# A change to a kernel

A Trainium2 kernel in raw Bass. Each change is traced through the code before it is run; then its result is given, and at the end why.

## The inputs

From the reference program:

~~~python
kernel_name = 'mk_early_fusion_embed_d1_tok_img512_r4_e080c5'
~~~

The reference program's inputs, by name, type and shape:

~~~text
x: float32 [16, 32, 32, 29]
x_txt: int32 [16, 77]
L0_tok_W: float32 [29, 128]
L0_txt_pos_table: float32 [512, 128]
L0_txt_nest_table: float32 [16, 128]
L0_txt_seg_table: float32 [8, 128]
L0_txt_W: float32 [384, 128]
L0_attn_kernel: float32 [24, 128, 64]
L0_attn_head_kernel: float32 [512, 128]
L0_ffn_ln_scale: float32 [128]
L0_ffn_ln_bias: float32 [128]
L0_ffn_shared_in_w: float32 [512, 128]
L0_ffn_shared_out_w: float32 [128, 256]
L0_ffn_shared_out_b: float32 [128]
L0_ffn_expert_in_w: float32 [512, 128]
L0_ffn_expert_out_weight: float32 [8, 128, 256]
L0_ffn_expert_out_bias: float32 [8, 128]
L0_ffn_group_gate_w: float32 [2, 128]
L0_ffn_expert_gate_w: float32 [8, 128]
L0_ffn_group_bias: float32 [2]
L0_ffn_expert_bias: float32 [8]
~~~

## The kernel

This version passes the check below. Parts that the changes do not touch are left out, as marked.

~~~python
from contextlib import ExitStack
import numpy as np
import concourse.bass as bass
from concourse import mybir
from concourse.alu_op_type import AluOpType as ALU
F32 = mybir.dt.float32
F32R = mybir.dt.float32r
I32 = mybir.dt.int32
ACT = mybir.ActivationFunctionType
AX = mybir.AxisListType
P = 128
B, HW, F = 16, 1024, 29
TXT = 77
T = HW + TXT
TP = T + 1
IMG = HW // P
NT = IMG + 1
TW = NT * P
D = 128
H, DH = 8, 64
PAIRS = H // 2
CHUNK = 368
CHUNKS = [(0, CHUNK), (CHUNK, CHUNK), (2 * CHUNK, TP - 2 * CHUNK)]
NC = len(CHUNKS)
STEPS = NC * NT
ALL = PAIRS * STEPS
GW = 3 * P
E, EG, HID = 8, 4, 256
KC = HID // P
EPS = 1e-5
NEST, SEG = 16, 8
LANES = 3
NP = 2
def rows(t):
    return P if t < IMG else TXT
def queries(j):
    return P if j < IMG else TP - IMG * P
def plan(attn, post, prep):
    at = [[] for _ in range(ALL)]
    if attn:
        for q in range(PAIRS * NC - 1):
            at[NT * (q + 1) + 2].append(("sum", q))
        for j in range(NT):
            at[j].append(("v", j))
    if post:
        at[1].append(("sum", PAIRS * NC - 1))
        for g in range(3):
            at[5 + g].append(("proj", g))
            at[15 + g].append(("turn2", g))
        at[19].append(("gate",))
        at[24].append(("count",))
        units = []
        for c in range(3):
            units += [("up", c, path, k, half) for path in range(2) for k in range(KC) for half in range(2)]
            units += [("pause",)] * 2
            units += [("shared", c)] + [("expert", 3 * c + j, g) for j in range(3) for g in range(2)]
        first, last = 25, 78
        for n, u in enumerate(units):
            if u != ("pause",):
                at[first + n * (last - first) // len(units)].append(u)
    if prep:
        at[56].append(("turnx",))
        at[57].append(("embed", 0))
        at[58].append(("embed", 1))
        for g in range(3):
            at[68 + g].append(("turn1", g))
    for p in range(PAIRS):
        if (attn and p < PAIRS - 1) or (prep and p == PAIRS - 1):
            nxt = (p + 1) % PAIRS
            qk = [("qk", nxt, what, c) for what in ("k", "q") for c in range(NC)]
            for n, u in enumerate(qk):
                at[STEPS * p + n // 2].append(u)
            mx = [("max", nxt, i, j, c) for i in range(2) for j in range(NT) for c in range(NC)]
            first, last = 3, 24
            for n, u in enumerate(mx):
                at[STEPS * p + first + n * (last - first) // len(mx)].append(u)
            at[STEPS * p + 25].append(("maxrow", nxt))
    return at
class Segment:
    def __init__(self, attn, post, prep, before):
        self.attn, self.post, self.prep = attn, post, prep
        self.at = plan(attn, post, prep)
        self.before = before
        self.uses = [0] * LANES
        self.bank, self.order = {}, {}
        n = 0
        for units in self.at:
            for u in units:
                k = n % LANES
                self.bank[u] = k
                self.uses[k] += 1
                self.order[u] = self.uses[k]
                n += 1
    def after(self, times):
        return [b + times * u for b, u in zip(self.before, self.uses)]
    def value(self, it, u):
        k = self.bank[u]
        return it * self.uses[k] + self.before[k] + self.order[u]
def fusion_kernel(nc, x, x_txt, tok_w, pos, nest, seg, txt_w, attn_w, head_w, ln_scale, ln_bias,
                  sh_in, sh_out, sh_out_b, ex_in, ex_out, ex_out_b, group_w, expert_w,
                  group_b, expert_b, pe_table, out):
    ctx = ExitStack()
    text_dram = nc.dram_tensor("text_rows", (B, TXT, D), F32, kind="Internal").ap()
    resid_dram = nc.dram_tensor("resid_rows", (B, P, NT * D), F32, kind="Internal").ap()
    def sb(stack, name, shape, dt=F32):
        return stack.enter_context(nc.sbuf_tensor(name, shape, dt))
    def sem(name):
        return ctx.enter_context(nc.semaphore(name))
    scores = ctx.enter_context(nc.psum_tensor("scores", [P, 2, 2, 512], F32))
    o_ps = ctx.enter_context(nc.psum_tensor("o_ps", [P, 512], F32))
    work = ctx.enter_context(nc.psum_tensor("work", [P, LANES, 512], F32))
# ... lines 112 to 139 left out
    with ExitStack() as tmp:
# ... lines 141 to 167 left out
        N_ZEROED = 4
        @block.gpsimd
        def _(pool):
            nc.gpsimd.memset(ident[:], 0.0).then_inc(s_pool, 1)
            pool.wait_ge(s_pool, 1)
            nc.gpsimd.affine_select(out=ident[:], in_=ident[:], compare_op=ALU.not_equal, fill=1.0,
                                    base=0, pattern=[[-1, P]], channel_multiplier=1).then_inc(s_pool, 1)
            nc.gpsimd.iota(iota_e[:], pattern=[[1, NEST]], base=0, channel_multiplier=0,
                           allow_small_or_imprecise_dtypes=True).then_inc(s_pool, 1)
# ... lines 177 to 209 left out
        NG = len(groups)
        @block.tensor
        def _(pe):
            pe.wait_ge(raw_loaded, 16 * 28)
            pe.wait_ge(s_pool, 2)
            nc.tensor.transpose(work[:, 0, 0:2 + E], gates_raw[:], ident[0:2 + E, 0:2 + E])
            nc.tensor.transpose(work[:, 0, 16:16 + TXT], pos_raw[:], ident[0:TXT, 0:TXT])
            nc.tensor.transpose(work[:, 0, 128:128 + NEST + SEG], tab_raw[:],
                                ident[0:NEST + SEG, 0:NEST + SEG]).then_inc(s_turned, 1)
            pe.wait_ge(s_dve, 1)
            nc.tensor.transpose(work[0:TXT, 1, 0:B], idx[:, 0, :], ident[0:B, 0:B])
            nc.tensor.transpose(work[0:TXT, 1, B:2 * B], idx[:, 1, :], ident[0:B, 0:B]).then_inc(s_turned, 1)
            pe.wait_ge(s_taken, 1)
            nc.tensor.matmul(work[0:TXT, 2, 0:D], pos_t[:], txt_wr[:, 0, :], start=True, stop=True)
            nc.tensor.matmul(work[0:NEST + SEG, 2, D:2 * D], tabs_n[:], txt_wr[:, 1, :], start=True, stop=False)
            nc.tensor.matmul(work[0:NEST + SEG, 2, D:2 * D], tabs_s[:], txt_wr[:, 2, :],
                             start=False, stop=True).then_inc(s_turned, 1)
            pe.wait_ge(s_taken, 3)
            for g in range(4):
                for i in range(4):
                    last = nc.tensor.transpose(scores[0:NEST + SEG, g // 2, g % 2, i * TXT:(i + 1) * TXT],
                                               onehot[:, 4 * g + i, :], ident[0:TXT, 0:TXT])
                last.then_inc(s_turned, 1)
            for g in range(4):
                pe.wait_ge(s_taken, 4 + g)
                for i in range(4):
                    last = nc.tensor.matmul(scores[0:TXT, g // 2, g % 2, i * D:(i + 1) * D],
                                            hot_t[:, 4 * g + i, :], rows24[:], start=True, stop=True)
                last.then_inc(s_turned, 1)
            for g, group in enumerate(groups):
                if g >= LANES:
                    pe.wait_ge(s_taken, 8 + g - LANES)
                for i, (src, _) in enumerate(group):
                    last = nc.tensor.transpose(work[:, g % LANES, i * P:(i + 1) * P], src, ident[:])
                last.then_inc(s_turned, 1)
        @block.scalar
        def _(act):
            act.wait_ge(raw_loaded, 16 * 28)
            v = attn_raw[:].rearrange("p (h w) n -> p w h n", w=3)
            nc.scalar.copy(wqk_hi[:, 0], v[:, 0])
            nc.scalar.copy(wqk_hi[:, 1], v[:, 1])
            nc.scalar.copy(wv_hi[:].rearrange("p (h n) -> p h n", h=H), v[:, 2]).then_inc(s_hi, 1)
        @block.vector
        def _(dve):
# ... lines 254 to 258 left out
            chain = s_chain
            def then(ins):
                done[0] += 1
                ins.then_inc(chain, 1)
                dve.wait_ge(chain, done[0])
            dve.wait_ge(loaded, 16)
# ... lines 265 to 293 left out
            for w, (a, n) in enumerate(((0, NEST), (NEST, SEG))):
                last = nc.vector.tensor_tensor(onehot[:, :, a:a + n],
                                               idx_t[:, w, :].unsqueeze(2).broadcast_to((TXT, B, n)),
                                               iota_e[:, 0:n].unsqueeze(1).broadcast_to((TXT, B, n)), ALU.is_equal)
            last.then_inc(s_taken, 1)
            dve.wait_ge(s_turned, 3)
            then(nc.vector.tensor_copy(base[:], work[0:TXT, 2, 0:D]))
# ... lines 301 to 305 left out
            for g in range(4):
# ... lines 307 to 310 left out
                if g == 3:
                    ins.then_inc(s_text, 1)
            for g, group in enumerate(groups):
                dve.wait_ge(s_turned, 12 + g)
# ... lines 315 to 321 left out
                for i in range(len(group)):
# ... lines 323 to 331 left out
                    if i < len(group) - 1:
                        then(ins)
                ins.then_inc(s_taken, 1)
            dve.wait_ge(s_hi, 1)
            v = attn_raw[:].rearrange("p (h w) n -> p w h n", w=3)
# ... lines 337 to 353 left out
    h_in = sb(ctx, "h_in", [P, NT, D])
    h_out = sb(ctx, "h_out", [P, NT, D])
# ... lines 356 to 359 left out
    flat_hi = sb(ctx, "flat_hi", [P, 2, GW], F32R)
    flat_lo = sb(ctx, "flat_lo", [P, 2, GW], F32R)
    hid = sb(ctx, "hid", [P, 2, KC, GW])
    hid_hi = sb(ctx, "hid_hi", [P, KC, GW], F32R)
    hid_lo = sb(ctx, "hid_lo", [P, KC, GW], F32R)
    stats = sb(ctx, "stats", [P, NT, 6])
    mean2 = [sb(ctx, f"mean2_{n}", [P, NT]) for n in range(2)]
    mdiff = sb(ctx, "mdiff", [P, NT])
    msq = sb(ctx, "msq", [P, NT])
    var = [sb(ctx, f"var_{n}", [P, NT]) for n in range(2)]
    minus_half = sb(ctx, "minus_half", [P, NT])
    rstd = [sb(ctx, f"rstd_{n}", [P, NT]) for n in range(2)]
    shift = [sb(ctx, f"shift_{n}", [P, NT]) for n in range(2)]
# ... lines 373 to 400 left out
    rstd_ready = [sem(f"rstd_ready{n}") for n in range(2)]
    shift_ready = [sem(f"shift_ready{n}") for n in range(2)]
    norm_ready = [sem(f"norm_ready{n}") for n in range(2)]
    flat_split = sem("flat_split")
# ... lines 405 to 407 left out
    tanh_ready = sem("tanh_ready")
# ... lines 409 to 412 left out
    first = Segment(True, False, True, pro.after(1))
    loop = Segment(True, True, True, first.after(1))
    last = Segment(True, True, False, loop.after(B - 2))
    epi = Segment(False, True, False, last.after(1))
    def wait(eng, s, v):
        if not isinstance(v, int) or v > 0:
            eng.wait_ge(s, v)
    def wait_filled(eng, seg, it, u):
        wait(eng, filled[seg.bank[u]], seg.value(it, u))
    def wait_drained(eng, seg, it, *units):
        for k in range(LANES):
            of_bank = [u for u in units if seg.bank[u] == k]
            if of_bank:
                wait(eng, drained[k], seg.value(it, max(of_bank, key=seg.order.get)))
    def wait_bank(eng, seg, it, u, *needed):
        wait(eng, drained[seg.bank[u]], seg.value(it, u) - 1)
        wait_drained(eng, seg, it, *[n for n in needed if seg.bank[n] != seg.bank[u]])
    def run(eng, step):
        def iteration(seg, it, b):
            for s in range(ALL):
                step(seg, it, b, s)
        iteration(pro, 0, -1)
        iteration(first, 0, 0)
        with eng.Fori(1, B - 1) as b:
            iteration(loop, b - 1, b)
        iteration(last, 0, B - 1)
        iteration(epi, 0, B)
    def cut(s):
        return s // STEPS, s % STEPS // NT, s % NT
    def summed(s):
        return (NT - 1) * (s // NT) + max(s % NT, 1)
    block = ctx.enter_context(nc.Block())
    @block.tensor
    def _(pe):
# ... lines 447 to 460 left out
        def unit(seg, it, b, u):
            k, kind = seg.bank[u], u[0]
            w = work[:, k, :]
            wait_bank(pe, seg, it, u, *needs(u))
            if kind == "v":
                j = u[1]
# ... lines 467 to 481 left out
            elif kind == "maxrow":
                pe.wait_ge(max_ready, PAIRS * b + (u[1] - 1) % PAIRS + 2)
                mm = nc.tensor.transpose(w[0:2 * NT, 0:P], neg_max[:], ident[:])
            elif kind == "sum":
                q = u[1]
                bb = b - 1 if q == PAIRS * NC - 1 else b
                pe.wait_ge(sums_done, (NT - 1) * (PAIRS * NC * bb + q + 1))
                cw = CHUNKS[q % NC][1]
                for i in range(2):
# ... lines 491 to 499 left out
            elif kind in ("turn1", "turn2"):
                g, n = u[1], int(kind == "turn2")
                item = b - 1 if n else b + 1
                pe.wait_ge(norm_ready[n], NT * item + 3 * g + 3)
                for j in range(3):
                    mm = nc.tensor.transpose(w[:, j * P:(j + 1) * P],
# ... lines 506 to 510 left out
            elif kind == "count":
                pe.wait_ge(counted, b)
                for g in range(3):
                    mm = nc.tensor.transpose(w[:, g * P:(g + 1) * P],
                                             counts[:, 4 * g:4 * g + 4, :].rearrange("p a n -> p (a n)"), ident[:])
            elif kind == "up":
                _, c, path, k2, half = u
                pe.wait_ge(flat_split, 3 * (b - 1) + c + 1)
                m = 2 * half + k2
                for n, (wt, y) in enumerate(((up_hi, flat_hi), (up_hi, flat_lo), (up_lo, flat_hi))):
# ... lines 521 to 532 left out
            elif kind == "expert":
                _, t, g = u
                pe.wait_ge(hid_split, 3 * KC * (b - 1) + KC * (t // 3 + 1))
                cols = slice(t % 3 * P, (t % 3 + 1) * P)
                ops = [(k2, h, wt) for k2 in range(KC)
                       for h, wt in ((hid_hi, down_hi), (hid_lo, down_hi), (hid_hi, down_lo))]
                for n, (k2, h, wt) in enumerate(ops):
                    mm = nc.tensor.matmul(w, h[:, k2, cols], wt[:, k2, g * EG * D:(g + 1) * EG * D],
                                          start=(n == 0), stop=(n == len(ops) - 1))
            elif kind == "turnx":
                pe.wait_ge(x_loaded, 16 * (b + 2))
                for g in range(2):
                    mm = nc.tensor.transpose(w[:, g * P:(g + 1) * P],
                                             counts[:, 4 * g:4 * g + 4, :].rearrange("p a n -> p (a n)"), ident[:])
            elif kind == "embed":
                g = u[1]
                mm = nc.tensor.matmul(w, x_t[:, g * P:(g + 1) * P], tok_blocks[:].rearrange("p a n -> p (a n)"),
                                      start=True, stop=True)
            mm.then_inc(filled[k], 1)
        def score(seg, b, s):
            p, c, t = cut(s)
            if s % STEPS == 0:
                pe.wait_ge(max_loaded, 64 * (PAIRS * b + p + 1))
            wait(pe, probs_ready, ALL * b + s - 1)
            c0, cw = CHUNKS[c]
            n = rows(t)
            for i in range(2):
                o = scores[0:n, s % 2, i, 0:cw]
                nc.tensor.matmul(o, k_a[p % 2][i][:, t * P:t * P + n], q_a[p % 2][i][:, c0:c0 + cw],
                                 start=True, stop=False)
                mm = nc.tensor.matmul(o, k_b[p % 2][i][:, t * P:t * P + n], q_b[p % 2][i][:, c0:c0 + cw],
                                      start=False, stop=True)
            mm.then_inc(scores_ready, 1)
        def weigh(seg, it, b, s):
            p, c, t = cut(s)
            pe.wait_ge(probs_ready, ALL * b + s + 1)
            if s < NT:
                wait_drained(pe, seg, it, ("v", t))
            if t == 0:
                wait(pe, heads_out, PAIRS * NC * b + s // NT)
            cw, n = CHUNKS[c][1], rows(t)
            for i in range(2):
                h = 2 * p + i
                mm = nc.tensor.matmul(o_ps[64 * i:64 * i + 64, 0:cw], values[0:n, t, h * DH:(h + 1) * DH],
                                      probs[0:n, s % NP, i, 0:cw], start=(t == 0), stop=(t == NT - 1))
            mm.then_inc(probs_used, 1)
        def step(seg, it, b, s):
            if seg.attn:
                score(seg, b, s)
                if s > 0:
                    weigh(seg, it, b, s - 1)
            for u in seg.at[s]:
                unit(seg, it, b, u)
            if seg.attn and s == ALL - 1:
                weigh(seg, it, b, s)
        pe.wait_ge(prepared, 1)
        run(pe, step)
    @block.scalar
    def _(act):
        def unit(seg, it, b, u):
            k, kind = seg.bank[u], u[0]
            w = work[:, k, :]
            if kind not in ("v", "qk", "turn1", "turn2", "count", "up", "turnx") or (kind == "up" and u[4]):
                return
            wait_filled(act, seg, it, u)
            if kind == "v":
                wait(act, probs_used, ALL * b)
                nc.scalar.copy(values[:, u[1], :], w).then_inc(drained[k], 1)
            elif kind == "qk":
                _, p, what, c = u
                c0, cw = CHUNKS[c]
                for i in range(2):
                    src = w[64 * i:64 * i + 64, 0:cw]
                    a, z = (k_a, k_a) if what == "k" else (q_a, q_b)
                    nc.scalar.copy(a[p % 2][i][0:64, c0:c0 + cw], src)
                    o = 64 if what == "k" else 0
                    ins = nc.scalar.copy(z[p % 2][i][o:o + 64, c0:c0 + cw], src)
                ins.then_inc(qk_hi, 1)
            elif kind == "turn1":
                g = u[1]
                nc.scalar.copy(yt_hi[:, g * GW:(g + 1) * GW], w[:, 0:GW]).then_inc(yt_hi_ready, 1)
            elif kind == "turn2":
                g = u[1]
                nc.scalar.activation(normed[:, g * GW:(g + 1) * GW], w[:, 0:GW], ACT.Identity,
                                     bias=ln_cols[:, 1:2], scale=ln_cols[:, 0:1]).then_inc(drained[k], 1)
            elif kind == "count":
                nc.scalar.copy(counts_t[:], w[:, 0:3 * P]).then_inc(drained[k], 1)
            elif kind == "turnx":
                nc.scalar.copy(x_t, w[:, 0:2 * P]).then_inc(drained[k], 1)
            elif kind == "up":
                _, c, path, k2, half = u
                nc.scalar.activation(hid[:, path, k2, :], w[:, 0:GW], ACT.Tanh, scale=0.5).then_inc(tanh_ready, 1)
        def normalise(n, item, src):
            act.wait_ge(shift_ready[n], item + 1)
            for j in range(NT):
                nc.scalar.activation(normed[:, j * D:(j + 1) * D], src[:, j, :], ACT.Identity,
                                     bias=shift[n][:, j:j + 1], scale=rstd[n][:, j:j + 1]).then_inc(norm_ready[n], 1)
        def heads(seg, it, b, q):
            act.wait_ge(probs_used, ALL * b + NT * (q + 1))
            if q == 0 and seg.post:
                wait_filled(act, seg, it, ("proj", 2))
            c0, cw = CHUNKS[q % NC]
            nc.scalar.copy(heads_t[:, q // NC, c0:c0 + cw], o_ps[:, 0:cw]).then_inc(heads_out, 1)
        def step(seg, it, b, s):
            if seg.attn:
                p, c, t = cut(s)
                act.wait_ge(scores_ready, ALL * b + s + 1)
                wait(act, probs_used, ALL * b + s - NP + 1)
                if not isinstance(b, int) or b > 0 or s >= NP:
                    wait(act, sums_done, (NT - 1) * PAIRS * NC * b + summed(s - NP))
                cw, n = CHUNKS[c][1], rows(t)
                nc.scalar.activation(probs[0:n, s % NP, :, 0:cw], scores[0:n, s % 2, :, 0:cw], ACT.Exp,
                                     scale=DH ** -0.5).then_inc(probs_ready, 1)
                if t == 0 and s > 0:
                    heads(seg, it, b, s // NT - 1)
            if seg.post and s == 11:
                normalise(1, b - 1, h_out)
            if seg.prep and s == 63:
                normalise(0, b + 1, h_in)
            if seg.post and s == 20:
                act.wait_ge(sel_ready, b)
                nc.scalar.activation(e_exp[:], e_sel[:], ACT.Exp).then_inc(sel_exp, 1)
            for u in seg.at[s]:
                unit(seg, it, b, u)
            if seg.attn and s == ALL - 1:
                heads(seg, it, b, PAIRS * NC - 1)
# ... lines 659 to 661 left out
    def _(dve):
        done = [0]
        def then(ins):
            done[0] += 1
            ins.then_inc(s_chain, 1)
            dve.wait_ge(s_chain, done[0])
        def unit(seg, it, b, u):
# ... lines 669 to 673 left out
            if kind == "qk":
# ... lines 675 to 678 left out
                for i in range(2):
# ... lines 680 to 683 left out
                    else:
                        ins = nc.vector.tensor_tensor(q_a[p % 2][i][64:128, c0:c0 + cw], src,
                                                      q_b[p % 2][i][0:64, c0:c0 + cw], ALU.subtract)
                ins.then_inc(drained[k], 1)
            elif kind == "max":
                _, p, i, j, c = u
                n = queries(j)
                keys = min(CHUNKS[c][1], T - CHUNKS[c][0])
                nc.vector.tensor_reduce(part_max[0:n, i * NT + j, c:c + 1], w[0:n, 0:keys], AX.X,
                                        ALU.max).then_inc(drained[k], 1)
                if (i, j, c) == (1, NT - 1, NC - 1):
                    wait_drained(dve, seg, it, u)
                    nc.vector.tensor_reduce(neg_max[:], part_max[:], AX.X, ALU.max, negate=True).then_inc(max_ready, 1)
            elif kind == "maxrow":
                wait(dve, max_loaded, 64 * (PAIRS * b + (u[1] - 1) % PAIRS + 1))
                nc.vector.tensor_copy(max_rows[:], w[0:2 * NT, 0:P]).then_inc(drained[k], 1)
            elif kind == "sum":
# ... lines 701 to 705 left out
                o = heads_t[:, q // NC, c0:c0 + cw]
                nc.vector.tensor_tensor(o, w[:, 0:cw], o, ALU.mult).then_inc(drained[k], 1)
            elif kind == "proj":
                g = u[1]
                dve.wait_ge(resid_loaded, 16 * b)
                o = h_out[:, 3 * g:3 * g + 3, :].rearrange("p a n -> p (a n)")
                nc.vector.tensor_tensor(o, w[:, 0:GW], o, ALU.add).then_inc(drained[k], 1)
            elif kind == "turn1":
                g = u[1]
                dve.wait_ge(yt_hi_ready, 3 * (b + 1) + g + 1)
                cols = slice(g * GW, (g + 1) * GW)
                nc.vector.tensor_tensor(yt_lo[:, cols], w[:, 0:GW], yt_hi[:, cols], ALU.subtract).then_inc(drained[k], 1)
            elif kind == "gate":
                nc.vector.tensor_tensor(logits[:], w[:, 0:NT * (2 + E)].rearrange("p (a n) -> p a n", a=NT),
                                        gate_b[:].unsqueeze(1).broadcast_to((P, NT, 2 + E)),
                                        ALU.add).then_inc(drained[k], 1)
                wait_drained(dve, seg, it, u)
                choose()
            elif kind == "up":
                _, c, path, k2, half = u
                o = hid[:, path, k2, :]
                if half == 0:
                    dve.wait_ge(tanh_ready, 12 * (b - 1) + 4 * c + 2 * path + k2 + 1)
                    nc.vector.scalar_tensor_tensor(out=o, in0=o, scalar=1.0, in1=w[:, 0:GW], op0=ALU.add,
                                                   op1=ALU.mult).then_inc(drained[k], 1)
                else:
                    wait_drained(dve, seg, it, ("up", c, path, k2, 0))
                    nc.vector.scalar_tensor_tensor(out=o, in0=o, scalar=0.5, in1=w[:, 0:GW], op0=ALU.mult,
                                                   op1=ALU.mult).then_inc(drained[k], 1)
                    if path == 1:
                        wait_drained(dve, seg, it, u)
                        then(nc.vector.tensor_copy(hid_hi[:, k2, :], o))
                        nc.vector.tensor_tensor(hid_lo[:, k2, :], o, hid_hi[:, k2, :],
                                                ALU.subtract).then_inc(hid_split, 1)
                if u == ("up", 0, 1, 1, 1):
                    split_flat(seg, it, 2)
            elif kind == "shared":
                c = u[1]
                o = h_out[:, 3 * c:3 * c + 3, :].rearrange("p a n -> p (a n)")
                nc.vector.tensor_tensor(o, w[:, 0:GW], o, ALU.add).then_inc(drained[k], 1)
            elif kind == "expert":
                _, t, g = u
                wait_drained(dve, seg, it, ("expert", t, 0) if g else ("shared", t // 3))
                o = h_out[:, t, :]
                for e in range(EG):
# ... lines 751 to 753 left out
                    if e < EG - 1:
                        then(ins)
                ins.then_inc(drained[k], 1)
            elif kind == "embed":
                g = u[1]
                wait(dve, seeded, 32 * (b + 2))
                o = h_in[:, 4 * g:4 * g + 4, :].rearrange("p a n -> p (a n)")
                nc.vector.tensor_tensor(o, w, o, ALU.add).then_inc(drained[k], 1)
        def split_flat(seg, it, c):
            wait_drained(dve, seg, it, ("turn2", c))
            src = normed[:, c * GW:(c + 1) * GW]
            then(nc.vector.tensor_copy(flat_hi[:, c % 2, :], src))
            nc.vector.tensor_tensor(flat_lo[:, c % 2, :], src, flat_hi[:, c % 2, :], ALU.subtract).then_inc(flat_split, 1)
        def statistics(n, src):
            for j in range(NT):
                ins = nc.vector.bn_stats(stats[:, j, :], src[:, j, :])
            then(ins)
            nc.vector.tensor_tensor(mean2[n][:], stats[:, :, 1], stats[:, :, 4], ALU.add)
            nc.vector.tensor_tensor(msq[:], stats[:, :, 2], stats[:, :, 5], ALU.add)
            then(nc.vector.tensor_tensor(mdiff[:], stats[:, :, 1], stats[:, :, 4], ALU.subtract))
            then(nc.vector.scalar_tensor_tensor(out=mdiff[:], in0=mdiff[:], scalar=0.25, in1=mdiff[:],
                                                op0=ALU.mult, op1=ALU.mult))
            ins = nc.vector.scalar_tensor_tensor(out=var[n][:], in0=msq[:], scalar=1.0 / D, in1=mdiff[:],
                                                 op0=ALU.mult, op1=ALU.add)
            then(ins)
            scale, eps = (1.0 + EPS, EPS * EPS) if n else (1.0, EPS)
            nc.vector.tensor_scalar(var[n][:], var[n][:], scale, eps, ALU.mult, ALU.add).then_inc(var_ready[n], 1)
        def shifts(n, item):
            dve.wait_ge(rstd_ready[n], item + 1)
            nc.vector.scalar_tensor_tensor(out=shift[n][:], in0=mean2[n][:], scalar=-0.5, in1=rstd[n][:],
                                           op0=ALU.mult, op1=ALU.mult).then_inc(shift_ready[n], 1)
        def choose():
            nc.vector.tensor_tensor(g_on[:, 0, :], logits[:, :, 0], logits[:, :, 1], ALU.is_ge)
            then(nc.vector.tensor_tensor(g_on[:, 1, :], logits[:, :, 1], logits[:, :, 0], ALU.is_gt))
            for g, o in ((0, e_tmp), (1, e_sel)):
                ins = nc.vector.tensor_tensor(o[:], logits[:, :, 2 + g * EG:2 + (g + 1) * EG],
                                              g_on[:, g, :].unsqueeze(2).broadcast_to((P, NT, EG)), ALU.mult)
            then(ins)
            then(nc.vector.tensor_tensor(e_sel[:], e_sel[:], e_tmp[:], ALU.add))
            then(nc.vector.tensor_reduce(e_max[:], e_sel[:], AX.X, ALU.max))
            for d in (1, 2, 3):
                nc.vector.tensor_tensor(beats[:, d - 1, :, 0:EG - d], e_sel[:, :, d:], e_sel[:, :, 0:EG - d], ALU.is_gt)
            then(nc.vector.tensor_copy(rank[:], four[:].unsqueeze(1).broadcast_to((P, NT, EG))))
            nc.vector.tensor_tensor(e_sel[:], e_sel[:], e_max[:].unsqueeze(2).broadcast_to((P, NT, EG)),
                                    ALU.subtract).then_inc(sel_ready, 1)
            for d in (1, 2, 3):
                m = beats[:, d - 1, :, 0:EG - d]
                then(nc.vector.tensor_tensor(rank[:, :, 0:EG - d], rank[:, :, 0:EG - d], m, ALU.add))
                then(nc.vector.tensor_tensor(rank[:, :, d:], rank[:, :, d:], m, ALU.subtract))
            then(nc.vector.tensor_scalar(rank[:], rank[:], 1.5, None, ALU.is_lt))
        def weights(b):
            for g in range(2):
                nc.vector.tensor_tensor(counts[:, 0:NT, g * EG:(g + 1) * EG], rank[:],
                                        g_on[:, g, :].unsqueeze(2).broadcast_to((P, NT, EG)), ALU.mult)
            nc.vector.memset(counts[:, 0:NT, E:E + 1], 1.0).then_inc(counted, 1)
            dve.wait_ge(sel_exp, b)
            nc.vector.tensor_tensor(e_tmp[:], e_exp[:], rank[:], ALU.mult)
            then(nc.vector.tensor_reduce(den[:, 0, :], e_exp[:], AX.X, ALU.add))
            then(nc.vector.tensor_reduce(den[:, 1, :], e_tmp[:], AX.X, ALU.add))
            then(nc.vector.scalar_tensor_tensor(out=den[:, 0, :], in0=den[:, 0, :], scalar=1e-8, in1=den[:, 1, :],
                                                op0=ALU.mult, op1=ALU.add))
            then(nc.vector.reciprocal(den[:, 1, :], den[:, 0, :]))
            then(nc.vector.tensor_tensor(e_tmp[:], e_tmp[:], den[:, 1, :].unsqueeze(2).broadcast_to((P, NT, EG)),
                                         ALU.mult))
            for g in range(2):
                ins = nc.vector.tensor_tensor(comb[:, :, g * EG:(g + 1) * EG], e_tmp[:],
                                              g_on[:, g, :].unsqueeze(2).broadcast_to((P, NT, EG)), ALU.mult)
            then(ins)
        def step(seg, it, b, s):
            if s == 0:
                if done[0]:
                    nc.vector.sem_clear(s_chain)
                done[0] = 0
            for u in seg.at[s]:
                unit(seg, it, b, u)
            if seg.post:
                if s == 8:
                    wait_drained(dve, seg, it, *[("proj", g) for g in range(3)])
                    statistics(1, h_out)
                if s == 10:
                    shifts(1, b - 1)
                if s in (16, 17):
                    split_flat(seg, it, s - 16)
                if s == 21:
                    weights(b)
            if seg.prep:
                if s == 59:
                    wait_drained(dve, seg, it, ("embed", 1))
                    statistics(0, h_in)
                if s == 62:
                    shifts(0, b + 1)
        nc.vector.sem_clear(s_chain)
        for r in range(2):
            for i in range(2):
                nc.vector.memset(q_b[r][i][64:128, :].bitcast(F32), 0.0)
                then(nc.vector.memset(k_b[r][i][64:128, :].bitcast(F32), 0.0))
                nc.vector.memset(k_b[r][i][64:65, :].bitcast(F32), 1.0)
# ... lines 851 to 860 left out
        run(dve, step)
    @block.gpsimd
    def _(pool):
        def root(n, item):
            pool.wait_ge(var_ready[n], item + 1)
            nc.gpsimd.tensor_tensor(rstd[n][:], var[n][:], minus_half[:], ALU.pow).then_inc(rstd_ready[n], 1)
        def step(seg, it, b, s):
            if seg.post and s == 9:
                root(1, b - 1)
            if seg.prep and s == 60:
                root(0, b + 1)
            if not seg.attn:
                return
            p, c, t = cut(s)
            if t == 0:
                return
            q = s // NT
            cw, n = CHUNKS[c][1], rows(t)
            pool.wait_ge(probs_ready, ALL * b + s + 1)
            acc = sums[0:n, q % 2, :, 0:cw]
            if t == 1:
                nc.gpsimd.tensor_tensor(acc, probs[:, (s - 1) % NP, :, 0:cw], probs[:, s % NP, :, 0:cw],
                                        ALU.add).then_inc(sums_done, 1)
            else:
                pool.wait_ge(sums_done, (NT - 1) * (PAIRS * NC * b + q) + t - 1)
                nc.gpsimd.tensor_tensor(acc, acc, probs[0:n, s % NP, :, 0:cw], ALU.add).then_inc(sums_done, 1)
        pool.wait_ge(prepared, 1)
        run(pool, step)
    @block.sync
    def _(sp):
        def wait_then(sem_wait, *args):
            sem_wait(*args)
            sp.sem_inc(sp_passed, 1)
        x_rows = x.rearrange("b h w f -> b (h w) f").rearrange("b (p j) f -> b p j f", j=IMG)
        out_img = out[:, 0:HW, :].rearrange("b (p j) d -> b p j d", j=IMG)
        def seed(n):
            sp.dma_start(h_in[:, 0:IMG, :], pe_table.rearrange("(p j) d -> p j d", j=IMG)).then_inc(seeded, 16)
            sp.dma_start(h_in[0:TXT, IMG, :], text_dram[n]).then_inc(seeded, 16)
        def step(seg, it, b, s):
            if seg.post and s == 0:
                wait_then(sp.wait_ge, resid_stored, 16 * b)
                sp.dma_start(h_out[:].rearrange("p a n -> p (a n)"), resid_dram[b - 1]).then_inc(resid_loaded, 16)
            if seg.prep and s == 30:
                if seg.post:
                    wait_then(wait_drained, sp, seg, it, ("count",))
                sp.dma_start(counts[:, 0:IMG, 0:F], x_rows[b + 1]).then_inc(x_loaded, 16)
                wait_then(wait, sp, norm_ready[0], NT * (b + 1))
                seed(b + 1)
            if seg.prep and s == 62:
                wait_then(wait_drained, sp, seg, it, ("embed", 1))
                sp.dma_start(resid_dram[b + 1], h_in[:].rearrange("p a n -> p (a n)")).then_inc(resid_stored, 16)
                wait_then(sp.wait_ge, resid_stored, 16 * (b + 2))
            for u in seg.at[s]:
                if u[0] == "maxrow":
                    wait_then(wait_drained, sp, seg, it, u)
                    for i in range(2):
                        row = q_b[u[1] % 2][i][64:65, :].bitcast(F32)
                        r = i * NT
                        sp.dma_start(row[:, 0:HW].rearrange("p (a n) -> p a n", a=IMG),
                                     max_rows[r:r + IMG, :].bitcast(F32)).then_inc(max_loaded, 16)
                        sp.dma_start(row[:, HW:TP], max_rows[r + IMG:r + NT, 0:TP - HW].bitcast(F32)).then_inc(max_loaded, 16)
            if seg.post and s == 80:
                wait_then(wait_drained, sp, seg, it, ("expert", NT - 1, 1))
                sp.dma_start(out_img[b - 1], h_out[:, 0:IMG, :]).then_inc(out_stored, 16)
                sp.dma_start(out[b - 1, HW:T, :], h_out[0:TXT, IMG, :]).then_inc(out_stored, 16)
                wait_then(sp.wait_ge, out_stored, 32 * b)
        sp.wait_ge(prepared, 1)
        run(sp, step)
    ctx.close()
_INS = ['x', 'x_txt', 'L0_tok_W', 'L0_txt_pos_table', 'L0_txt_nest_table', 'L0_txt_seg_table', 'L0_txt_W',
# ... lines 931 to 934 left out
def position_table():
    position = np.arange(HW, dtype=np.float32)[:, None]
    div_term = np.exp(np.arange(0, D, 2, dtype=np.float32) * np.float32(-np.log(10000.0) / D))
    table = np.zeros((HW, D), dtype=np.float32)
    table[:, 0::2] = np.sin(position * div_term)
    table[:, 1::2] = np.cos(position * div_term)
    return table
def kernel(**inputs):
# ... lines 943 to 946 left out
    for name in _INS + ["pe_table"]:
        a = np.ascontiguousarray(inputs[name] if name in inputs else position_table())
        arrays[f"in_{name}_dram"] = a
        args.append(nc.dram_tensor(f"in_{name}_dram", a.shape, mybir.dt.from_np(a.dtype), kind="ExternalInput").ap())
    args.append(nc.dram_tensor("out_0_dram", (B, T, D), F32, kind="ExternalOutput").ap())
# ... lines 952 to 955 left out
~~~

## The check

Each version is built for the chip and then run in the instruction-level simulator with its race detector on. The run must end, and the outputs must be finite and agree with the reference within bounds. A version can fail by a data race, a semaphore race, a deadlock, NaN or inf, wrong values, a read of memory that it has not written, or a refusal by the build. The simulator fills memory that was never written with NaN and refuses most reads of bytes that still belong to an earlier tile. The race detector takes semaphore waits and drains, with what follows from them, as order. Queue order serves between TensorE's matmuls and transposes, except in the row-tile case below; on another engine it does not order a compute instruction's write after an earlier compute instruction's read, whatever the distance. It also counts as data races, when nothing orders them, two engines on one PSUM bank and 32-partition quadrant, reads included; two matmuls from different row tiles of one tiling mode into one bank and quadrant; and two Pool instructions in which different Q7 cores both read or both write the same 16 partitions, the cores being counted from each operand's start partition. A wait on an engine's compute instruction covers its earlier compute instructions. Most reads of SBUF or PSUM bytes last written under another tensor's name are refused, padding included.

## Change 1, to the kernel above

~~~diff
--- before.py
+++ after.py
@@ -31,50 +31,84 @@
 NEST, SEG = 16, 8
 LANES = 3
 NP = 2
+PROJ, STATS, TURN, GATE, WEIGHTS = 3, 9, 13, 17, 20
+EMBED = 58
+MAXROW = 22
+STORE = 102
+PAUSE = ("pause",)
 def rows(t):
     return P if t < IMG else TXT
 def queries(j):
     return P if j < IMG else TP - IMG * P
+LOAD = {"v": (65, 0, 50), "qk": (48, 95, 130), "max": (16, 50, 0), "maxrow": (10, 50, 0), "sum": (65, 290, 0),
+        "proj": (264, 55, 0), "turn1": (30, 50, 50), "turn2": (30, 0, 50), "gate": (60, 180, 0),
+        "count": (30, 0, 50), "up": (48, 60, 20), "upx": (48, 160, 0), "shared": (200, 50, 0),
+        "expert": (135, 130, 0), "turnx": (20, 0, 40), "embed": (90, 70, 0)}
+STEP = (130, 0, 70)
+def load(u):
+    return LOAD["upx" if u[0] == "up" and u[2:] == (1, u[3], 1) else u[0]]
 def plan(attn, post, prep):
     at = [[] for _ in range(ALL)]
+    used = [list(STEP) if attn else [0, 0, 0] for _ in range(ALL)]
+    def put(s, u):
+        at[s].append(u)
+        used[s] = [a + b for a, b in zip(used[s], load(u))]
+    def fill(units, first, last):
+        def place(level):
+            s, trial, places = first, [list(x) for x in used], []
+            for u in units:
+                if u == PAUSE:
+                    s += 1
+                    continue
+                while s <= last:
+                    new = [a + b for a, b in zip(trial[s], load(u))]
+                    if max(new) <= level or trial[s] == list(STEP):
+                        break
+                    s += 1
+                if s > last:
+                    return None
+                trial[s] = new
+                places.append((s, u))
+            return places
+        level = min(max(x) for x in used)
+        while place(level) is None:
+            level += 5
+        for s, u in place(level):
+            put(s, u)
     if attn:
+        for j in range(NT):
+            put(j, ("v", j))
         for q in range(PAIRS * NC - 1):
-            at[NT * (q + 1) + 2].append(("sum", q))
-        for j in range(NT):
-            at[j].append(("v", j))
+            put(NT * (q + 1) + 2, ("sum", q))
     if post:
-        at[1].append(("sum", PAIRS * NC - 1))
+        put(1, ("sum", PAIRS * NC - 1))
         for g in range(3):
-            at[5 + g].append(("proj", g))
-            at[15 + g].append(("turn2", g))
-        at[19].append(("gate",))
-        at[24].append(("count",))
-        units = []
-        for c in range(3):
-            units += [("up", c, path, k, half) for path in range(2) for k in range(KC) for half in range(2)]
-            units += [("pause",)] * 2
-            units += [("shared", c)] + [("expert", 3 * c + j, g) for j in range(3) for g in range(2)]
-        first, last = 25, 78
-        for n, u in enumerate(units):
-            if u != ("pause",):
-                at[first + n * (last - first) // len(units)].append(u)
+            put(PROJ + 2 * g, ("proj", g))
+            put(TURN + g, ("turn2", g))
+        put(GATE, ("gate",))
+        used[GATE + 1][1] += 200
+        used[WEIGHTS][1] += 200
+        put(WEIGHTS + 2, ("count",))
     if prep:
-        at[56].append(("turnx",))
-        at[57].append(("embed", 0))
-        at[58].append(("embed", 1))
+        put(EMBED, ("turnx",))
+        for g in range(2):
+            put(EMBED + 1 + g, ("embed", g))
+        used[EMBED + 3][1] += 300
         for g in range(3):
-            at[68 + g].append(("turn1", g))
+            put(EMBED + 8 + g, ("turn1", g))
     for p in range(PAIRS):
         if (attn and p < PAIRS - 1) or (prep and p == PAIRS - 1):
             nxt = (p + 1) % PAIRS
-            qk = [("qk", nxt, what, c) for what in ("k", "q") for c in range(NC)]
-            for n, u in enumerate(qk):
-                at[STEPS * p + n // 2].append(u)
-            mx = [("max", nxt, i, j, c) for i in range(2) for j in range(NT) for c in range(NC)]
-            first, last = 3, 24
-            for n, u in enumerate(mx):
-                at[STEPS * p + first + n * (last - first) // len(mx)].append(u)
-            at[STEPS * p + 25].append(("maxrow", nxt))
+            units = [("qk", nxt, what, c) for what in ("k", "q") for c in range(NC)]
+            units += [("max", nxt, i, j, c) for i in range(2) for j in range(NT) for c in range(NC)]
+            fill(units, STEPS * p, STEPS * p + MAXROW - 1)
+            put(STEPS * p + MAXROW, ("maxrow", nxt))
+    if post:
+        units = []
+        for c in range(3):
+            units += [("up", c, path, k, half) for path in (1, 0) for k in range(KC) for half in range(2)]
+            units += [PAUSE, ("shared", c)] + [("expert", 3 * c + j, g) for j in range(3) for g in range(2)]
+        fill(units, WEIGHTS + 3, STORE - 2)
     return at
 class Segment:
     def __init__(self, attn, post, prep, before):
@@ -363,7 +397,8 @@
     hid_hi = sb(ctx, "hid_hi", [P, KC, GW], F32R)
     hid_lo = sb(ctx, "hid_lo", [P, KC, GW], F32R)
     stats = sb(ctx, "stats", [P, NT, 6])
-    mean2 = [sb(ctx, f"mean2_{n}", [P, NT]) for n in range(2)]
+    mean2 = sb(ctx, "mean2", [P, NT])
+    neg_mean = [sb(ctx, f"neg_mean{n}", [P, NT]) for n in range(2)]
     mdiff = sb(ctx, "mdiff", [P, NT])
     msq = sb(ctx, "msq", [P, NT])
     var = [sb(ctx, f"var_{n}", [P, NT]) for n in range(2)]
@@ -541,6 +576,8 @@
                                           start=(n == 0), stop=(n == len(ops) - 1))
             elif kind == "turnx":
                 pe.wait_ge(x_loaded, 16 * (b + 2))
+                if seg.post:
+                    pe.wait_ge(flat_split, 3 * b)
                 for g in range(2):
                     mm = nc.tensor.transpose(w[:, g * P:(g + 1) * P],
                                              counts[:, 4 * g:4 * g + 4, :].rearrange("p a n -> p (a n)"), ident[:])
@@ -577,11 +614,16 @@
                                       probs[0:n, s % NP, i, 0:cw], start=(t == 0), stop=(t == NT - 1))
             mm.then_inc(probs_used, 1)
         def step(seg, it, b, s):
+            units = seg.at[s]
             if seg.attn:
                 score(seg, b, s)
                 if s > 0:
+                    early = len(units) // 2 if s % NT else 0
+                    for u in units[:early]:
+                        unit(seg, it, b, u)
+                    units = units[early:]
                     weigh(seg, it, b, s - 1)
-            for u in seg.at[s]:
+            for u in units:
                 unit(seg, it, b, u)
             if seg.attn and s == ALL - 1:
                 weigh(seg, it, b, s)
@@ -622,9 +664,9 @@
             elif kind == "up":
                 _, c, path, k2, half = u
                 nc.scalar.activation(hid[:, path, k2, :], w[:, 0:GW], ACT.Tanh, scale=0.5).then_inc(tanh_ready, 1)
-        def normalise(n, item, src):
+        def normalise(n, item, src, g):
             act.wait_ge(shift_ready[n], item + 1)
-            for j in range(NT):
+            for j in range(3 * g, 3 * g + 3):
                 nc.scalar.activation(normed[:, j * D:(j + 1) * D], src[:, j, :], ACT.Identity,
                                      bias=shift[n][:, j:j + 1], scale=rstd[n][:, j:j + 1]).then_inc(norm_ready[n], 1)
         def heads(seg, it, b, q):
@@ -645,11 +687,11 @@
                                      scale=DH ** -0.5).then_inc(probs_ready, 1)
                 if t == 0 and s > 0:
                     heads(seg, it, b, s // NT - 1)
-            if seg.post and s == 11:
-                normalise(1, b - 1, h_out)
-            if seg.prep and s == 63:
-                normalise(0, b + 1, h_in)
-            if seg.post and s == 20:
+            if seg.post and TURN - 2 <= s <= TURN:
+                normalise(1, b - 1, h_out, s - TURN + 2)
+            if seg.prep and EMBED + 5 <= s <= EMBED + 7:
+                normalise(0, b + 1, h_in, s - EMBED - 5)
+            if seg.post and s == GATE + 2:
                 act.wait_ge(sel_ready, b)
                 nc.scalar.activation(e_exp[:], e_sel[:], ACT.Exp).then_inc(sel_exp, 1)
             for u in seg.at[s]:
@@ -720,7 +762,7 @@
                                         gate_b[:].unsqueeze(1).broadcast_to((P, NT, 2 + E)),
                                         ALU.add).then_inc(drained[k], 1)
                 wait_drained(dve, seg, it, u)
-                choose()
+                choose_group()
             elif kind == "up":
                 _, c, path, k2, half = u
                 o = hid[:, path, k2, :]
@@ -737,7 +779,7 @@
                         then(nc.vector.tensor_copy(hid_hi[:, k2, :], o))
                         nc.vector.tensor_tensor(hid_lo[:, k2, :], o, hid_hi[:, k2, :],
                                                 ALU.subtract).then_inc(hid_split, 1)
-                if u == ("up", 0, 1, 1, 1):
+                if u == ("up", 0, 0, 1, 1):
                     split_flat(seg, it, 2)
             elif kind == "shared":
                 c = u[1]
@@ -764,13 +806,15 @@
             src = normed[:, c * GW:(c + 1) * GW]
             then(nc.vector.tensor_copy(flat_hi[:, c % 2, :], src))
             nc.vector.tensor_tensor(flat_lo[:, c % 2, :], src, flat_hi[:, c % 2, :], ALU.subtract).then_inc(flat_split, 1)
-        def statistics(n, src):
-            for j in range(NT):
+        def statistics(src, tiles):
+            for j in tiles:
                 ins = nc.vector.bn_stats(stats[:, j, :], src[:, j, :])
-            then(ins)
-            nc.vector.tensor_tensor(mean2[n][:], stats[:, :, 1], stats[:, :, 4], ALU.add)
+            return ins
+        def moments(n):
+            nc.vector.tensor_tensor(mean2[:], stats[:, :, 1], stats[:, :, 4], ALU.add)
             nc.vector.tensor_tensor(msq[:], stats[:, :, 2], stats[:, :, 5], ALU.add)
             then(nc.vector.tensor_tensor(mdiff[:], stats[:, :, 1], stats[:, :, 4], ALU.subtract))
+            nc.vector.tensor_scalar(neg_mean[n][:], mean2[:], -0.5, None, ALU.mult)
             then(nc.vector.scalar_tensor_tensor(out=mdiff[:], in0=mdiff[:], scalar=0.25, in1=mdiff[:],
                                                 op0=ALU.mult, op1=ALU.mult))
             ins = nc.vector.scalar_tensor_tensor(out=var[n][:], in0=msq[:], scalar=1.0 / D, in1=mdiff[:],
@@ -778,11 +822,7 @@
             then(ins)
             scale, eps = (1.0 + EPS, EPS * EPS) if n else (1.0, EPS)
             nc.vector.tensor_scalar(var[n][:], var[n][:], scale, eps, ALU.mult, ALU.add).then_inc(var_ready[n], 1)
-        def shifts(n, item):
-            dve.wait_ge(rstd_ready[n], item + 1)
-            nc.vector.scalar_tensor_tensor(out=shift[n][:], in0=mean2[n][:], scalar=-0.5, in1=rstd[n][:],
-                                           op0=ALU.mult, op1=ALU.mult).then_inc(shift_ready[n], 1)
-        def choose():
+        def choose_group():
             nc.vector.tensor_tensor(g_on[:, 0, :], logits[:, :, 0], logits[:, :, 1], ALU.is_ge)
             then(nc.vector.tensor_tensor(g_on[:, 1, :], logits[:, :, 1], logits[:, :, 0], ALU.is_gt))
             for g, o in ((0, e_tmp), (1, e_sel)):
@@ -791,6 +831,7 @@
             then(ins)
             then(nc.vector.tensor_tensor(e_sel[:], e_sel[:], e_tmp[:], ALU.add))
             then(nc.vector.tensor_reduce(e_max[:], e_sel[:], AX.X, ALU.max))
+        def rank_experts():
             for d in (1, 2, 3):
                 nc.vector.tensor_tensor(beats[:, d - 1, :, 0:EG - d], e_sel[:, :, d:], e_sel[:, :, 0:EG - d], ALU.is_gt)
             then(nc.vector.tensor_copy(rank[:], four[:].unsqueeze(1).broadcast_to((P, NT, EG))))
@@ -827,21 +868,22 @@
             for u in seg.at[s]:
                 unit(seg, it, b, u)
             if seg.post:
-                if s == 8:
-                    wait_drained(dve, seg, it, *[("proj", g) for g in range(3)])
-                    statistics(1, h_out)
-                if s == 10:
-                    shifts(1, b - 1)
-                if s in (16, 17):
-                    split_flat(seg, it, s - 16)
-                if s == 21:
+                for g in range(3):
+                    if s == PROJ + 2 * g + 1:
+                        wait_drained(dve, seg, it, ("proj", g))
+                        then(statistics(h_out, range(3 * g, 3 * g + 3)))
+                if s == STATS:
+                    moments(1)
+                if s in (TURN + 2, TURN + 3):
+                    split_flat(seg, it, s - TURN - 2)
+                if s == GATE + 1:
+                    rank_experts()
+                if s == WEIGHTS:
                     weights(b)
-            if seg.prep:
-                if s == 59:
-                    wait_drained(dve, seg, it, ("embed", 1))
-                    statistics(0, h_in)
-                if s == 62:
-                    shifts(0, b + 1)
+            if seg.prep and s == EMBED + 3:
+                wait_drained(dve, seg, it, ("embed", 1))
+                then(statistics(h_in, range(NT)))
+                moments(0)
         nc.vector.sem_clear(s_chain)
         for r in range(2):
             for i in range(2):
@@ -864,10 +906,12 @@
         def root(n, item):
             pool.wait_ge(var_ready[n], item + 1)
             nc.gpsimd.tensor_tensor(rstd[n][:], var[n][:], minus_half[:], ALU.pow).then_inc(rstd_ready[n], 1)
+            pool.wait_ge(rstd_ready[n], item + 1)
+            nc.gpsimd.tensor_tensor(shift[n][:], neg_mean[n][:], rstd[n][:], ALU.mult).then_inc(shift_ready[n], 1)
         def step(seg, it, b, s):
-            if seg.post and s == 9:
+            if seg.post and s == STATS:
                 root(1, b - 1)
-            if seg.prep and s == 60:
+            if seg.prep and s == EMBED + 3:
                 root(0, b + 1)
             if not seg.attn:
                 return
@@ -906,7 +950,7 @@
                 sp.dma_start(counts[:, 0:IMG, 0:F], x_rows[b + 1]).then_inc(x_loaded, 16)
                 wait_then(wait, sp, norm_ready[0], NT * (b + 1))
                 seed(b + 1)
-            if seg.prep and s == 62:
+            if seg.prep and s == EMBED + 3:
                 wait_then(wait_drained, sp, seg, it, ("embed", 1))
                 sp.dma_start(resid_dram[b + 1], h_in[:].rearrange("p a n -> p (a n)")).then_inc(resid_stored, 16)
                 wait_then(sp.wait_ge, resid_stored, 16 * (b + 2))
@@ -919,7 +963,7 @@
                         sp.dma_start(row[:, 0:HW].rearrange("p (a n) -> p a n", a=IMG),
                                      max_rows[r:r + IMG, :].bitcast(F32)).then_inc(max_loaded, 16)
                         sp.dma_start(row[:, HW:TP], max_rows[r + IMG:r + NT, 0:TP - HW].bitcast(F32)).then_inc(max_loaded, 16)
-            if seg.post and s == 80:
+            if seg.post and s == STORE:
                 wait_then(wait_drained, sp, seg, it, ("expert", NT - 1, 1))
                 sp.dma_start(out_img[b - 1], h_out[:, 0:IMG, :]).then_inc(out_stored, 16)
                 sp.dma_start(out[b - 1, HW:T, :], h_out[0:TXT, IMG, :]).then_inc(out_stored, 16)
~~~

### Trace

1. The diff, in its order.
   - Constants and `plan`: new step numbers (`PROJ, STATS, TURN, GATE, WEIGHTS = 3, 9, 13, 17, 20`, `EMBED = 58`, `MAXROW = 22`, `STORE = 102`) and a load-based `fill`. The "up" list now runs `for path in (1, 0)`, and one PAUSE replaces two.
   - SBUF: `mean2` becomes one [P, NT] buffer, and `neg_mean` gets two.
   - PE: "turnx" gains a wait on `flat_split`, and `step` issues half of the units before `weigh(s-1)`.
   - ACT: `normalise` works three tiles at a time, and the step numbers move.
   - DVE: `choose` is split, `split_flat(2)` is tied to `("up", 0, 0, 1, 1)`, statistics run per group, `moments` writes `neg_mean`, and `shifts` is removed.
   - Pool: `root` also writes `shift` and increments `shift_ready`.
   - SP: the residual store moves to step 61 and the output store to step 102.

2. Is `mean2` safe as one buffer? In `moments`, DVE writes `mean2` and `msq`, then `then(... mdiff ...)` waits for its own completion, which covers both earlier writes. `neg_mean[n]` reads `mean2` after that. The next `then` covers this read, so a later `moments` can overwrite `mean2`. `var_ready` rides on a later DVE instruction, so it covers `neg_mean`.

3. Removing `shifts` removes `dve.wait_ge(rstd_ready[n], item + 1)`. Can DVE overwrite `var[n]` or `neg_mean[n]` while Pool still reads the previous item? Pool's second instruction increments `shift_ready`. ACT waits for that in `normalise` and increments `norm_ready`; PE waits for it in turn1 or turn2 and increments `filled`. DVE waits on turn1's fill, or on turn2's drain in `split_flat`. That chain orders DVE behind Pool. Pool's `shift` reads `rstd` after `pool.wait_ge(rstd_ready[n], item + 1)`, which satisfies the Trainium skill (GPSIMD Engine Reference) on one Pool instruction reading another's output. All operands are SBUF.

4. Group statistics: proj lands at steps 3, 5 and 7, `bn_stats` at 4, 6 and 8, and `moments` at 9. Each group has `wait_drained(... ("proj", g))` and a `then`. ACT's heads for q = 0 occur at step 9 and wait for proj 2, placed at step 7, so `heads_t` is not overwritten early. Pool's root at step 9 waits for DVE's step 9. PE's step 9 needs exp(8), which needs Pool sums only through step 6, so there is no circle. At step 61 the units behind `weigh(60)` need exp(60), which needs sums through step 58; Pool has those before its root.

5. Early units: at step s with s % 9 != 0, half the units precede `weigh(s-1)`. Could a bank wait there block on ACT behind exp(s)? exp(s) needs `scores_ready` for s, already issued, plus `probs_used` through s-2 and Pool sums through s-2. None needs `weigh(s-1)`, so the move is sound.

6. Semaphores counted by order of units are the next place, since the "up" list changed order. The new list for c = 0 is (path 1, k 0, half 0), (1,0,1), (1,1,0), (1,1,1), (0,0,0), (0,0,1), (0,1,0), (0,1,1). ACT handles half 0 only and does `.then_inc(tanh_ready, 1)` for each. So the counts in body b = 1 become 1 after (path 1, k 0), 2 after (1, k 1), 3 after (0, k 0) and 4 after (0, k 1). Earlier segments have `post` False, so the count starts at 0.

7. The DVE side is untouched by the diff: `dve.wait_ge(tanh_ready, 12 * (b - 1) + 4 * c + 2 * path + k2 + 1)`. For its first up unit (c = 0, path = 1, k2 = 0, b = 1) this is 0 + 0 + 2 + 0 + 1 = 3. In the old order path 0 came first, so the first wait was 1 and the formula matched. Now DVE wants the third tanh, which is that of (path 0, k 0).

8. Can ACT reach the third tanh while DVE stands at that wait? ACT needs (0, k 0, half 0) filled, and that is at least four units after (1, k 0, half 0) in PE order. Banks rotate with `k = n % LANES`, LANES = 3, where n is the unit's place in the segment. Let the first up unit be number m, in bank m % 3. Unit m + 3 uses the same bank, and `wait_bank` makes PE wait for `drained[bank] >= value - 1`, meaning that unit m is drained. Only DVE drains an "up" unit (`.then_inc(drained[k], 1)` in the half 0 branch, after the tanh wait). PE stops at unit m + 3 at the latest, and (0, 0, half 0) is unit m + 4 or later, so it is never filled. Other units in between only push it further away.

9. Could anything else supply `tanh_ready`? The only printed increment is in ACT's up branch, and each needs its own half 0 fill. At most (1, k 0) and (1, k 1) can be filled, as units m and m + 2, giving a count of 2 against 3. DVE stays, PE stays on `drained`, ACT stays on `filled`. The circle is closed in the first loop iteration, whatever the placement by `fill`.

10. Remaining places. `split_flat(2)` follows the eighth unit, the last reader of chunk 0 in slot 0, so its buffer reuse is right. "turnx" waits for 3·b, the count after three splits in body b, in line with DVE's order if the eighth up unit lies before step 58. `hid_hi` reuse is behind DVE's own wait on the previous experts' fills. Part of `unit` and `needs` is left out for PE; no line in them could release DVE's printed wait. `STORE` = 102 lies below ALL = 108, and the last expert is at step 100 or earlier.

11. Weighing: the new Pool chain, the single `mean2` and the early units all close. The one fault is the unchanged index formula for `tanh_ready` against the reversed path order. It is certain on every schedule and met at the first up unit of b = 1. The kernel is expected to hang there, with DVE waiting for 3, ACT able to give at most 2, and PE waiting for a drain.

Verdict before the run: it deadlocks (chance of passing: 3 in 100).

### Result

The version deadlocked.

~~~text
DeadlockException: Deadlock detected!
simulate(): machine quiescent with 7 timeline(s) still parked — deadlock:
  Core 0: ACT waits for PE, PE waits for ACT.
  The program has branches, so an instruction said to be still to come may never run.
  Core 0: ACT is stuck at I-7698 (Activation, kernel.py:666): work_filled1 (Sem112) is 140 and must be >= 141. PE I-2141 (Matmult, kernel.py:509) adds 1 on each pass of its loop, and PE is stuck in that loop at I-2740; 211 more instructions would add to it.
  Core 0: PE is stuck at I-2740 (EventSemaphore, just before kernel.py:556): work_drained0 (Sem114) is 140 and must be >= 141. ACT I-7401 (TensorCopy, kernel.py:642) adds 1 on each pass of its loop, and ACT is stuck in that loop at I-7698; 211 more instructions would add to it.
  Core 0: DVE is stuck at I-10402 (TensorScalarPtr, kernel.py:771): tanh_ready (Sem143) is 2 and must be >= 3. ACT I-7684 (Activation, kernel.py:666) adds 1 on each pass of its loop, and ACT is stuck in that loop at I-7698; 35 more instructions would add to it.
  Core 0: SP is stuck at I-14002 (EventSemaphore, just before kernel.py:963): work_drained1 (Sem115) is 139 and must be >= 166. ACT I-7428 (TensorCopy, kernel.py:642) adds 1 on each pass of its loop, and ACT is stuck in that loop at I-7698; 211 more instructions would add to it.
  Core 0: PL is stuck at I-13087 (RegisterAlu, just before kernel.py:930): probs_ready (Sem124) is 133 and must be >= 134. ACT I-7392 (Activation, kernel.py:686) adds 1 on each pass of its loop, and ACT is stuck in that loop at I-7698; 215 more instructions 
~~~

## Trying a fix

Step 7 found it: DVE's `tanh_ready` stands at 2 and must reach 3. Step 8's circle shows in PE's `work_drained0` and ACT's `work_filled1`, both 140 against 141. A repair must number the tanhs in the new order, path 1 before path 0.

~~~diff
--- before.py
+++ after.py
@@ -768,5 +768,5 @@
                 o = hid[:, path, k2, :]
                 if half == 0:
-                    dve.wait_ge(tanh_ready, 12 * (b - 1) + 4 * c + 2 * path + k2 + 1)
+                    dve.wait_ge(tanh_ready, 12 * (b - 1) + 4 * c + 2 * (1 - path) + k2 + 1)
                     nc.vector.scalar_tensor_tensor(out=o, in0=o, scalar=1.0, in1=w[:, 0:GW], op0=ALU.add,
                                                    op1=ALU.mult).then_inc(drained[k], 1)
~~~

For c = 0 and b = 1 the waits become 1 and 2 for path 1, then 3 and 4 for path 0, exactly ACT's count after each tanh; the terms in c and b are unchanged. DVE then drains, which frees PE and ACT. `hid_split` still counts two per chunk. The risk is a later fault that the hang hid, such as the `turnx` wait or a race in the moved steps; the trace found none, so passing is likely. Chance of passing: 90 in 100.

The patched version passed the check.

The run confirms the forecast: with the wait renumbered for the new order, the version passes, moved steps and `turnx` wait included (not run on a chip). The patch cures the fault. It changes one expression, adds no wait and gives up no part of the change or its overlap. No other printed wait has a unit's path in a formula for its target. `hid_split` counts path 1 units alone, whose order among themselves is unchanged, and `split_flat(seg, it, 2)` already follows the new order.

## Why change 1 failed

The rule that decides the case is in the code: ACT adds one to `tanh_ready` per half 0 unit in list order, so DVE's target has to be at least the unit's place among the half 0 units. A larger target is safe only where that later tanh needs no drain that stands behind the wait. Before the change path 0 came first, and `2 * path` gave the place itself. After it, for c = 0 and b = 1, path 1's targets are 3 and 4 against places 1 and 2, and path 0's are 1 and 2 against places 3 and 4: the first is out of reach, and path 0's would no longer cover their own tanhs. A chip would hang too, since the Trainium skill (Debugging Trainium Hangs) lists unsatisfiable semaphore waits as a cause of hangs (not run).

The trace in hindsight. The verdict was right, and steps 6 to 9 decided it: the reversed order against the unchanged formula, the ceiling on the count, and PE's bank wait three units on. The result confirms the ceiling directly, and the banks on which PE and ACT stand fit units m + 3 and m + 4. Step 10 leaned on the left-out PE lines, but only to say that they cannot release DVE's printed wait.

To carry over. When a change reorders a list of units, recompute by hand each semaphore target that encodes a unit's place by formula, and compare it with the order in which the increments now happen. A target that is now too low lets the waiter pass before its data is there. For one that is now higher, check whether the bank rotation lets the awaited unit be reached before the waiting one drains.
